# A change to a kernel

A Trainium2 kernel in raw Bass. Each change is traced through the code before it is run; then its result is given, and at the end why.

## The inputs

From the reference program:

~~~python
kernel_name = 'mk_xattn_seq_d1_seqx_r4_dbc7b7'
~~~

The reference program's inputs, by name, type and shape:

~~~text
x: float32 [16, 128, 320]
ctx_2048: float32 [16, 128, 512]
L0_xattn_to_q_w: float32 [320, 320]
L0_xattn_to_k_w: float32 [512, 320]
L0_xattn_to_v_w: float32 [512, 320]
L0_xattn_to_k_object_w: float32 [512, 320]
L0_xattn_to_v_object_w: float32 [512, 320]
L0_xattn_to_k_others_w: float32 [512, 320]
L0_xattn_to_v_others_w: float32 [512, 320]
L0_xattn_to_k_ip_w: float32 [512, 320]
L0_xattn_to_v_ip_w: float32 [512, 320]
L0_xattn_to_out_w: float32 [320, 320]
L0_xattn_to_out_b: float32 [320]
~~~

## The kernel

This version passes the check below. Parts that the changes do not touch are left out, as marked.

~~~python
from contextlib import ExitStack
import numpy as np
import concourse.bass as bass
from concourse import mybir
F32 = mybir.dt.float32
F32R = mybir.dt.float32r
BF16 = mybir.dt.bfloat16
ALU = mybir.AluOpType
ACT = mybir.ActivationFunctionType
AX_X = mybir.AxisListType.X
B, S, C, CA = 16, 128, 320, 512
H, HD = 20, 16
G = 4
N_TXT, N_OBJ, N_OTH = 77, 4, 4
N_IP = S - N_TXT - N_OBJ - N_OTH
N_BIG = N_TXT + N_IP
N_SML = N_OBJ
PAIRS = B // 2
T2 = 2 * S
SCALE = 1.0 / float(np.sqrt(HD))
KC = CA // 128
XC = [128, 128, C - 256]
HT = 4
NT = H // HT
SLOTS_Q = [0, 0, 0, 1, 1, 2]
SLOTS_K = [0, 1, 2, 0, 1, 0]
KS = 16 * len(SLOTS_Q)
HH = H // 2
MS = 3 * G
MR = MS * HH
TERMS_C = [(128, k, i, j) for k in range(2) for i, j in ((0, 0), (0, 1), (1, 0))] + [(128, 2, 0, 0), (XC[2], 2, 1, 0)]
OW = (G + 1) * HD
CHUNKS_01, CHUNK_2 = 0, 1
Q_ORDER, K_ORDER = (CHUNKS_01, CHUNK_2), (CHUNK_2, CHUNKS_01)
RELAY = 12 * 16
N_VDMA = 4 * 16
class Pair:
    def __init__(self, index, parity, use):
        self.i, self.par, self.use = index, parity, use
def pair(i):
    return Pair(i, i % 2, i // 2)
def build(nc, xT, xn, cM, cS, wq, wkt, wvt, wki, wvi, wko, wvo, wkh, wvh, wo, bo, ident_d, krow_d, ind_d, out):
    ctx = ExitStack()
    with ctx:
        def sb(name, shape, dt=F32):
            return ctx.enter_context(nc.sbuf_tensor(name, shape, dt))
        def ps(name, shape):
            return ctx.enter_context(nc.psum_tensor(name, shape, F32))
        def sem(name):
            return ctx.enter_context(nc.semaphore(name))
# ... lines 51 to 63 left out
        ident = sb("ident", [128, 128])
# ... lines 65 to 90 left out
        vs_dram = nc.dram_tensor("vs_dram", (PAIRS, 2, 2 * N_SML, C), F32, kind="Internal").ap()
# ... lines 92 to 97 left out
        og = wvs_then_og[:, :].rearrange("p (b h g d) -> p b h g d", b=2, h=H, g=G)
        os = vsm_then_os[:, :].rearrange("p (h y d) -> p h y d", h=H, y=2)
        on = wq_then_on[:, 0:2 * 3 * 128].rearrange("p (b n) -> p b n", b=2)
        oT = [sb(f"oT{k}", [128, 2, 3 - k, 128], F32R) for k in range(2)]
        res = wo_then_res[:, 0:2 * C].rearrange("p (b n) -> p b n", b=2)
        ps_s = [ps(f"ps_s{k}", [128, HT, S]) for k in range(2)]
        ps_t = [ps(f"ps_t{k}", [128, HT, S]) for k in range(2)]
        ps_o = [ps(f"ps_o{k}", [128, 512]) for k in range(2)]
        ps_p = [ps(f"ps_p{k}", [128, 512]) for k in range(2)]
        w_ks, w_vs, w_q, w_k, w_v, w_o = (sem(n) for n in ("w_ks", "w_vs", "w_q", "w_k", "w_v", "w_o"))
        consts, zeros, spread_in, krow_in = sem("consts"), sem("zeros"), sem("spread_in"), sem("krow_in")
        w_hi, w_lo, x_hi, x_lo, c_hi, c_lo = (sem(n) for n in ("w_hi", "w_lo", "x_hi", "x_lo", "c_hi", "c_lo"))
        x_in = [sem(f"x_in{p}") for p in range(2)]
        c_in = [sem(f"c_in{p}") for p in range(2)]
        xn_in = [sem(f"xn_in{b}") for b in range(2)]
        casts = sem("casts")
        q_done, k_done, v_done = sem("q_done"), sem("k_done"), sem("v_done")
        q_hi, k_hi, q_rest, k_rest = sem("q_hi"), sem("k_hi"), sem("q_rest"), sem("k_rest")
        q_mid, k_mid, k_small = sem("q_mid"), sem("k_mid"), sem("k_small")
        q_parts, k_parts = sem("q_parts"), sem("k_parts")
        q_st = [sem(f"q_st{p}") for p in range(2)]
        k_st = [sem(f"k_st{p}") for p in range(2)]
        v_put, vip_out = sem("v_put"), sem("vip_out")
        v_in = [sem(f"v_in{p}") for p in range(2)]
        s_done, s_max, m_chain, m_parts = sem("s_done"), sem("s_max"), sem("m_chain"), sem("m_parts")
        mt_done, mt_out, m_st = sem("mt_done"), sem("mt_out"), sem("m_st")
        t_done, t_exp, pv_done = sem("t_done"), sem("t_exp"), sem("pv_done")
        z_inv, o_norm, o_half, o_sum = sem("z_inv"), sem("o_norm"), sem("o_half"), sem("o_sum")
        ot_low, x_low2 = sem("ot_low"), sem("x_low2")
        ot_done, ot_out, out_done, xb_done, res_done = (
            sem(n) for n in ("ot_done", "ot_out", "out_done", "xb_done", "res_done"))
        stored = [sem(f"stored{b}") for b in range(2)]
        sm_k, sm_v, sm_hi, sm_rest, sm_mid, sm_parts, sm_vout, sm_dram = (
            sem(n) for n in ("sm_k", "sm_v", "sm_hi", "sm_rest", "sm_mid", "sm_parts", "sm_vout", "sm_dram"))
        block = ctx.enter_context(nc.Block())
        @block.sync
        def _(sp):
            xn_v = xn.rearrange("(p b q) n -> p b q n", b=2, q=S)
            out_v = out.rearrange("(p b q) n -> p b q n", b=2, q=S)
            def addresses(i, *tensors):
                if not isinstance(i, int):
                    for t in tensors:
                        sp.snap(i * (t.size() // t.shape[0]) * 4)
            def load_x_turned(i, p):
                sp.dma_start(xT_sb[:, p, :, :], xT[i].rearrange("(k p) t -> p k t", p=128)).then_inc(x_in[p], 16)
            def load_tokens(i, p):
                load_x_turned(i, p)
                sp.dma_start(cT_sb[:, p, :, :], cM[i].rearrange("(k p) t -> p k t", p=128)).then_inc(c_in[p], 16)
            def load_next(q):
                addresses(q.i, xT, cM)
                sp.wait_ge(v_done, 3 * (q.i - 1))
                load_tokens(q.i, q.par)
            def stack(q, parts, slots, to, part_done, done, order):
                for n, c in enumerate(order):
                    for part in range(3):
                        sp.wait_ge(part_done[part], 2 * q.i + 1 + n)
                        for slot in [k for k in range(len(slots)) if slots[k] == part]:
                            rows = slice(16 * slot, 16 * slot + 16)
                            if c == CHUNKS_01:
                                sp.dma_start(to[q.par][rows, 0:16, :], parts[:, part, 0:2, :]).then_inc(done[q.par], 16)
                            else:
                                sp.dma_start(to[q.par][rows, 16:H, :], parts[0:XC[2], part, 2, :]).then_inc(done[q.par], 16)
            kp_v = kp[:, :, :, :, :].rearrange("p a c b t -> p a c (b t)")
            def stack_q(q):
                stack(q, qp, SLOTS_Q, qst, (q_hi, q_mid, q_parts), q_st, Q_ORDER)
            def stack_k(q):
                sp.wait_ge(k_small, 2 * q.i + 1)
                stack(q, kp_v, SLOTS_K, kst, (k_hi, k_mid, k_parts), k_st, K_ORDER)
# ... lines 166 to 175 left out
            def load_x(a, b):
                sp.dma_start(xn_sb[:, b, :], xn_v[a, b]).then_inc(xn_in[b], 16)
            def store(a, b):
                sp.wait_ge(res_done, 2 * a + b + 1)
                sp.dma_start(out_v[a, b], res[:, b, :]).then_inc(stored[b], 16)
            def step(q, a, first=False):
                if a is not None:
                    if not first:
                        sp.wait_ge(xb_done, 2 * a - 1)
                    load_x(a, 0)
                if q is not None:
                    stack_k(q)
                    stack_q(q)
                if a is not None:
                    if not first:
                        store(a - 1, 1)
                        sp.wait_ge(xb_done, 2 * a)
                    load_x(a, 1)
                if q is not None:
                    if not (isinstance(q.i, int) and q.i < 2):
                        sp.wait_ge(pv_done, 2 * NT * (q.i - 1))
                    spread_v(q)
                if a is not None:
                    store(a, 0)
# ... lines 200 to 213 left out
            stack_q(pair(0))
            sp.dma_start(ident[:, :], ident_d).then_inc(consts, 16)
            sp.dma_start(krow_f[:, :], krow_d).then_inc(consts, 16)
            sp.dma_start(bias[:, :], bo.partition_broadcast(128)).then_inc(consts, 16)
# ... lines 218 to 248 left out
        def _(pe):
            def q_chunk(q, to, c):
                cols = slice(c * 128, c * 128 + XC[c])
                if isinstance(q.i, int) and q.i == 0:
                    terms = [(wq_sb[0:XC[k], k, cols], xT_sb[0:XC[k], q.par, k, :]) for k in range(3)]
                else:
                    terms = [(wq_h[i][0:rows, k, cols], xT_h[j][0:rows, k, :]) for rows, k, i, j in TERMS_C]
                for n, (w, x) in enumerate(terms):
                    mm = nc.tensor.matmul(to, w, x, start=(n == 0), stop=(n == len(terms) - 1))
                return mm
# ... lines 259 to 269 left out
            def project_q2(q):
                if not (isinstance(q.i, int) and q.i == 0):
                    pe.wait_ge(k_rest, 2 * q.i + 2)
                q_chunk(q, ps_p[1][0:XC[2], 0:T2], 2).then_inc(q_done, 1)
            def k_chunk(q, bank, at, c):
                w = XC[c]
                view = ps_p[bank][0:w, at:at + T2].rearrange("p (b t) -> p b t", b=2)
                for g, (t0, n) in enumerate(((0, N_TXT), (N_TXT, N_IP))):
                    rhs = cT_sb[:, q.par, :, 2 * t0:2 * (t0 + n)].rearrange("p k (b t) -> p k b t", b=2)
                    for k in range(KC):
                        mm = nc.tensor.matmul(view[:, :, t0:t0 + n], wk_sb[g][:, k, c * 128:c * 128 + w],
                                              rhs[:, k, :, :], start=(k == 0), stop=(k == KC - 1))
                return mm
            def project_k2(q):
                pe.wait_ge(c_in[q.par], 16 * (q.use + 1))
                if isinstance(q.i, int) and q.i == 0:
                    pe.wait_ge(q_rest, 1)
                else:
                    pe.wait_ge(vip_out, q.i)
                k_chunk(q, 0, 0, 2).then_inc(k_done, 1)
            def project_k01(q, c):
                if c == 0:
                    if isinstance(q.i, int) and q.i == 0:
                        pe.wait_ge(q_rest, 2)
                    else:
                        pe.wait_ge(v_put, 2 * q.i)
                    k_chunk(q, 1, 0, 0)
                else:
                    k_chunk(q, 1, T2, 1).then_inc(k_done, 1)
            def project_v(q, n, part=(0, 1)):
                if 0 in part:
                    if n < 2 and isinstance(q.i, int) and q.i == 0:
                        pe.wait_ge(k_rest, 1 + n)
                    elif n < 2:
                        pe.wait_ge(q_rest, 2 * q.i + 1 + n)
                    else:
                        pe.wait_ge(v_put, 2 * q.i + 1)
                    if n == 0 and not (isinstance(q.i, int) and q.i == 0):
                        pe.wait_ge(c_lo, q.i)
                t0, m = [(0, N_TXT), (N_TXT, N_TXT), (2 * N_TXT, 2 * N_IP)][n]
                if isinstance(q.i, int) and q.i == 0:
                    terms = [(cT_sb[:, 0, k, t0:t0 + m], wv_sb[n // 2][:, k, :]) for k in range(KC)]
                else:
                    terms = [(cT_h[i][:, k, t0:t0 + m], wv_h[n // 2][j][:, k, :])
                             for k in range(KC) for i, j in ((0, 0), (0, 1), (1, 0))]
                half = len(terms) // 2
                for i in range(half * part[0], half * (part[-1] + 1)):
                    mm = nc.tensor.matmul(ps_p[n % 2][0:m, 0:C], *terms[i], start=(i == 0), stop=(i == len(terms) - 1))
                if 1 in part:
                    mm.then_inc(v_done, 1)
            def score_tile(a, b, t, fresh):
                n = 2 * a.i + b
                if t >= 2:
                    pe.wait_ge(s_max, NT * n + t - 1)
                elif not fresh:
                    if t == 0:
                        pe.wait_ge(s_max, NT * n)
                    else:
                        pe.wait_ge(mt_out, n)
                for j in range(HT):
                    h = t * HT + j
                    mm = nc.tensor.matmul(ps_s[t % 2][:, j, :], qst[a.par][0:KS, h, b * S:(b + 1) * S],
                                          kst[a.par][0:KS, h, b * S:(b + 1) * S], start=True, stop=True)
                mm.then_inc(s_done, 1)
            def turn_maxima(a, b):
                n = 2 * a.i + b
                pe.wait_ge(m_parts, n + 1)
                for half in range(2):
                    mm = nc.tensor.matmul(ps_s[1][0:MR, half, :], mp[:, half, :, :, :].rearrange("p a g h -> p (a g h)"),
                                          identb[:, :], start=True, stop=True)
                mm.then_inc(mt_done, 1)
            def exp_tile(a, b, t, fresh, last=False):
                n = 2 * a.i + b
                bank = t_bank(b, 1 + t)
                if last and t < 2:
                    pe.wait_ge(t_exp, NT * n + t - 1)
                    if b == 0 and t == 0:
                        pe.wait_ge(res_done, n - 1)
                elif t >= 2:
                    pe.wait_ge(t_exp, NT * n + t - 1)
                elif not fresh:
                    if t == 1:
                        pe.wait_ge(ot_low, n)
                    elif not (first_pair(a) and b == 1):
                        pe.wait_ge(res_done, n - 1)
                if t == 0:
                    pe.wait_ge(m_st, 16 * (n + 1))
                for j in range(HT):
                    h = t * HT + j
                    mm = nc.tensor.matmul(ps_t[bank][:, j, :], kst[a.par][:, h, b * S:(b + 1) * S],
                                          qst[a.par][:, h, b * S:(b + 1) * S], start=True, stop=True)
                mm.then_inc(t_done, 1)
            def value_tile(a, b, t, fresh):
                n = 2 * a.i + b
                bank = (n0(b) + t) % 2
                if not (fresh and t < 2):
                    pe.wait_ge(o_norm, NT * n + t - 1)
                if t == 0:
                    pe.wait_ge(v_put, 2 * a.i + 1 + b)
                    pe.wait_ge(v_in[a.par], N_VDMA * (a.use + 1))
                pe.wait_ge(t_exp, NT * n + t + 1)
                for j in range(HT):
                    h = t * HT + j
                    mm = nc.tensor.matmul(ps_o[bank][:, j * OW:(j + 1) * OW], pT[:, t, j, :],
                                          vbd[:, a.par, b, :, h * HD:(h + 1) * HD], start=True, stop=True)
                mm.then_inc(pv_done, 1)
            def turn_heads(n, b, last=False):
                if last:
                    bank = ps_p[0][:, :]
                    if b == 1 or n == B:
                        pe.wait_ge(ot_low, n - 1)
                    else:
                        pe.wait_ge(vip_out, PAIRS)
                else:
                    bank = ps_t[t_bank(b, 0)][:, :, :].rearrange("p j t -> p (j t)")
                    pe.wait_ge(t_exp, NT * n)
                pe.wait_ge(o_sum, n)
                for c in range(3):
                    cols = slice(c * 128, (c + 1) * 128)
                    mm = nc.tensor.transpose(bank[:, cols], on[:, 1 - b, cols], ident[:, :])
                mm.then_inc(ot_done, 1)
            def output(n, b, last=False):
                bank = ps_p[1][:, :] if last else ps_t[t_bank(b, NT + 1)][:, :, :].rearrange("p j t -> p (j t)")
                if not last:
                    pe.wait_ge(t_exp, NT * n + NT - 1)
                elif b == 1 or n == B:
                    pe.wait_ge(res_done, n - 1)
                else:
                    pe.wait_ge(v_put, 2 * PAIRS)
                pe.wait_ge(ot_low, n)
                for m, (rows, k, i, j) in enumerate(TERMS_C):
                    mm = nc.tensor.matmul(bank[:, 0:C], oT[j][0:rows, 1 - b, k, :], wo_h[i][0:rows, k, :],
                                          start=(m == 0), stop=(m == len(TERMS_C) - 1))
                mm.then_inc(out_done, 1)
            def attend(a, b, fresh, nxt, nb):
                n = 2 * a.i + b
                if nxt is not None:
                    if nb == 0:
                        pe.wait_ge(q_st[nxt.par], RELAY * (nxt.use + 1))
                        pe.wait_ge(k_st[nxt.par], RELAY * (nxt.use + 1))
                    score_tile(nxt, nb, 0, False)
                    score_tile(nxt, nb, 1, False)
                for t in range(NT):
                    value_tile(a, b, t, fresh)
                    if t + 2 < NT:
                        exp_tile(a, b, t + 2, fresh)
                        if nxt is not None:
                            score_tile(nxt, nb, t + 2, False)
                if not fresh:
                    output(n, b)
                if nxt is not None:
                    turn_maxima(nxt, nb)
            def step(q, a, first=False, last=False):
                if first:
                    pe.wait_ge(q_st[0], RELAY)
                    pe.wait_ge(k_st[0], RELAY)
                    for t in range(2):
                        score_tile(a, 0, t, True)
                    project_k2(q)
                    for t in range(2, 4):
                        score_tile(a, 0, t, True)
                    project_k01(q, 0)
                    score_tile(a, 0, 4, True)
                    project_k01(q, 1)
                elif q is not None:
                    project_k2(q)
                    for c in range(2):
                        project_k01(q, c)
                if first:
                    pe.wait_ge(casts, 3)
                    turn_maxima(a, 0)
                    pe.wait_ge(w_lo, 4)
                    project_q01(q)
                    project_q2(q)
                    pe.wait_ge(krow_in, 32)
                    for t in range(2):
                        exp_tile(a, 0, t, True)
                    pe.wait_ge(spread_in, 64)
                    pe.wait_ge(consts, 48)
                else:
                    turn_heads(2 * a.i, 0)
                    exp_tile(a, 0, 0, False)
                    if q is not None:
                        project_q01(q)
                    exp_tile(a, 0, 1, False)
                    if q is not None:
                        project_q2(q)
                attend(a, 0, first, a, 1)
                if q is not None:
                    project_v(q, 0)
                    if not last:
                        project_v(q, 1)
                turn_heads(2 * a.i + 1, 1)
                if q is not None:
                    project_v(q, 2)
                for t in range(2):
                    exp_tile(a, 1, t, False)
                attend(a, 1, False, q, 0)
# ... lines 468 to 472 left out
            for g in range(2):
                for c in range(3):
# ... lines 475 to 477 left out
                    for k in range(KC):
                        mm = nc.tensor.matmul(view[:, :, g * N_SML:(g + 1) * N_SML],
                                              wks_sb[:, g, k, c * 128:c * 128 + w], rhs[:, k, :, :],
                                              start=(k == 0), stop=(k == KC - 1))
            mm.then_inc(sm_k, 1)
            pe.wait_ge(w_k, 32)
            project_k2(pair(0))
            for c in range(2):
                project_k01(pair(0), c)
            pe.wait_ge(w_vs, 32)
            for g in range(2):
                for k in range(KC):
                    mm = nc.tensor.matmul(ps_o[g][0:B * N_SML, 0:C], cS_sb[:, k, g * B * N_SML:(g + 1) * B * N_SML],
                                          wvs_sb[:, g, k, :], start=(k == 0), stop=(k == KC - 1))
                mm.then_inc(sm_v, 1)
            pe.wait_ge(w_v, 32)
            for n in range(3):
                project_v(pair(0), n)
            step(pair(1), pair(0), first=True)
            step(pair(2), pair(1))
            with pe.Fori(0, (PAIRS - 4) // 2) as j:
                step(Pair(3 + 2 * j, 1, 1 + j), Pair(2 + 2 * j, 0, 1 + j))
                step(Pair(4 + 2 * j, 0, 2 + j), Pair(3 + 2 * j, 1, 1 + j))
            step(pair(PAIRS - 1), pair(PAIRS - 2), last=True)
            a, n = pair(PAIRS - 1), B - 2
            score_tile(a, 1, 0, False)
            project_v(a, 1, part=(0,))
            score_tile(a, 1, 1, False)
            project_v(a, 1, part=(1,))
            for t in range(2, NT):
                score_tile(a, 1, t, False)
            turn_heads(n, 0, last=True)
            for t in range(2):
                exp_tile(a, 0, t, False, last=True)
            for b in range(2):
                for t in range(NT):
                    value_tile(a, b, t, False)
                    if t == 1 and b == 1:
                        turn_heads(n + 1, 1, last=True)
                    if t + 2 < NT:
                        exp_tile(a, b, t + 2, False)
                    if t == 1 and b == 0:
                        turn_maxima(a, 1)
                output(n + b, b, last=True)
                if b == 0:
                    for t in range(2):
                        exp_tile(a, 1, t, False, last=True)
            turn_heads(B, 0, last=True)
            output(B, 0, last=True)
        @block.scalar
        def _(act):
            def q_high(q, c):
                act.wait_ge(q_done, 2 * q.i + 1 + c)
                if c == 0:
                    if not (isinstance(q.i, int) and q.i == 0):
                        act.wait_ge(q_st[1 - q.par], RELAY * (q.use + q.par))
                    nc.scalar.activation(qp[:, 0, 0:2, :].rearrange("p c t -> p (c t)"), ps_p[0][:, :],
                                         ACT.Copy).then_inc(q_hi, 1)
                else:
                    nc.scalar.activation(qp[0:XC[2], 0, 2, :], ps_p[1][0:XC[2], 0:T2], ACT.Copy).then_inc(q_hi, 1)
            def k_small_out(q):
                if not (isinstance(q.i, int) and q.i == 0):
                    act.wait_ge(k_st[1 - q.par], RELAY * (q.use + q.par))
                small = ksm[:, :, :, :, :].rearrange("p a c (i b) r -> p i (a c) b r", b=2)
                nc.scalar.activation(kp[:, :, :, :, N_BIG:S].rearrange("p a c b r -> p (a c) b r"),
                                     small[:, q.i, :, :, :], ACT.Copy).then_inc(k_small, 2)
            def k_high(q, n):
                act.wait_ge(k_done, 2 * q.i + 1 + n)
                if K_ORDER[n] == CHUNKS_01:
                    src = ps_p[1][:, :].rearrange("p (m t) -> p m t", t=S)
                    dst = kp[:, 0, 0:2, :, :].rearrange("p c b t -> p (c b) t")
                    nc.scalar.activation(dst[:, :, 0:N_BIG], src[:, :, 0:N_BIG], ACT.Copy).then_inc(k_hi, 1)
                else:
                    src = ps_p[0][0:XC[2], 0:T2].rearrange("p (m t) -> p m t", t=S)
                    nc.scalar.activation(kp[0:XC[2], 0, 2, :, 0:N_BIG], src[:, :, 0:N_BIG], ACT.Copy).then_inc(k_hi, 1)
            def q_middle(q, c):
                act.wait_ge(q_rest, 2 * q.i + 1 + c)
                rows, cs = (128, slice(0, 2)) if c == 0 else (XC[2], slice(2, 3))
                nc.scalar.activation(qp[0:rows, 1, cs, :], qr[0:rows, cs, :], ACT.Copy).then_inc(q_mid, 1)
            def k_middle(q, n):
                act.wait_ge(k_rest, 2 * q.i + 1 + n)
                rows, cs = (128, slice(0, 2)) if K_ORDER[n] == CHUNKS_01 else (XC[2], slice(2, 3))
                nc.scalar.activation(kp[0:rows, 1, cs, :, 0:N_BIG].rearrange("p c b t -> p (c b) t"),
                                     kr[0:rows, cs, :, :].rearrange("p c b t -> p (c b) t"), ACT.Copy).then_inc(k_mid, 1)
            def v_text(q, b, last=False):
                act.wait_ge(v_done, 3 * q.i + (3 if last else 1 + b))
                nc.scalar.activation(vbd[0:N_TXT, q.par, b, 0, :], ps_p[b][0:N_TXT, 0:C], ACT.Copy).then_inc(v_put, 1)
            def v_image(q, last=False):
                act.wait_ge(v_done, 3 * q.i + (2 if last else 3))
                if not (isinstance(q.i, int) and q.i == 0):
                    act.wait_ge(v_in[1 - q.par], N_VDMA * (q.use + q.par))
                nc.scalar.activation(vip[:, :], ps_p[0][0:2 * N_IP, 0:C], ACT.Copy).then_inc(vip_out, 1)
            def heads_out(n, b, last=False):
                act.wait_ge(ot_done, n)
                flat = ps_p[0][:, :] if last else ps_t[t_bank(b, 0)][:, :, :].rearrange("p j t -> p (j t)")
                dst = oT[0][:, 1 - b, :, :].rearrange("p c t -> p (c t)")
                nc.scalar.activation(dst, flat[:, 0:384], ACT.Copy).then_inc(ot_out, 1)
            def maxima_out(a, b):
                n = 2 * a.i + b
                act.wait_ge(mt_done, n + 1)
                if not (first_pair(a) and b == 0):
                    act.wait_ge(m_st, 16 * n)
                nc.scalar.activation(mT[:, :, :], ps_s[1][0:MR, 0:2, :], ACT.Copy).then_inc(mt_out, 1)
                act.wait_ge(mt_out, n + 1)
                act.dma_start(qst[a.par][KS:KS + MS, :, b * S:(b + 1) * S],
                              mT[:, :, :].rearrange("p f q -> p (f q)")).then_inc(m_st, 16)
            def exponentials(a, b, t, fresh):
                n = 2 * a.i + b
                bank = t_bank(b, 1 + t)
                act.wait_ge(t_done, NT * n + t + 1)
                if not fresh:
                    act.wait_ge(pv_done, NT * (n - 1) + t + 1)
                nc.scalar.activation(pT[:, t, :, :], ps_t[bank][:, :, :], ACT.Exp, scale=SCALE)\
                  .then_inc(t_exp, 1)
            def high_halves(q):
                act.wait_ge(x_in[q.par], 16 * (q.use + 1))
                act.wait_ge(q_done, 2 * q.i)
                nc.scalar.activation(xT_h[0][:, :, :], xT_sb[:, q.par, :, :], ACT.Copy).then_inc(x_hi, 1)
            def high_context(q):
                act.wait_ge(c_in[q.par], 16 * (q.use + 1))
                act.wait_ge(v_done, 3 * q.i)
                nc.scalar.activation(cT_h[0][:, :, :], cT_sb[:, q.par, :, :], ACT.Copy).then_inc(c_hi, 1)
            def attend(a, b, fresh, nxt, nb, middle=None):
                for t in range(2, NT):
                    exponentials(a, b, t, fresh)
                    if t == 3 and middle is not None:
                        q_middle(middle, 1)
                if nxt is not None:
                    maxima_out(nxt, nb)
            def step(q, a, first=False, last=False):
                if q is not None:
                    if not first:
                        high_halves(q)
                        high_context(q)
                    k_small_out(q)
                    k_high(q, 0)
                    k_middle(q, 0)
                    k_high(q, 1)
                if not first:
                    heads_out(2 * a.i, 0)
                if q is not None:
                    k_middle(q, 1)
                if first:
                    maxima_out(a, 0)
                else:
                    exponentials(a, 0, 0, False)
                if q is not None:
                    q_high(q, 0)
                if not first:
                    exponentials(a, 0, 1, False)
                if q is not None:
                    q_middle(q, 0)
                    q_high(q, 1)
                if first:
                    for t in range(2):
                        exponentials(a, 0, t, True)
                attend(a, 0, first, a, 1, q)
                if q is not None:
                    v_text(q, 0)
                    if not last:
                        v_text(q, 1)
                heads_out(2 * a.i + 1, 1)
                exponentials(a, 1, 0, False)
                if q is not None:
                    v_image(q, last)
                exponentials(a, 1, 1, False)
                attend(a, 1, False, q, 0)
# ... lines 645 to 647 left out
            q_middle(pair(0), 1)
            nc.scalar.activation(wq_h[0][:, :, :], wq_sb[:, :, :], ACT.Copy).then_inc(w_hi, 1)
            act.wait_ge(sm_k, 1)
            small_k = ps_s[0][:, :, :].rearrange("p j t -> p (j t)")
            nc.scalar.activation(ksm[:, 0, :, :, :].rearrange("p c b r -> p (c b r)"), small_k[:, 0:384],
                                 ACT.Copy).then_inc(sm_hi, 1)
            act.wait_ge(sm_parts, 1)
            k_small_out(pair(0))
            k_high(pair(0), 0)
            k_middle(pair(0), 0)
            k_high(pair(0), 1)
            k_middle(pair(0), 1)
            act.wait_ge(w_v, 32)
            for g in range(2):
                nc.scalar.activation(wv_h[g][0][:, :, :], wv_sb[g][:, :, :], ACT.Copy).then_inc(w_hi, 1)
            act.wait_ge(w_o, 16)
            nc.scalar.activation(wo_h[0][:, :, :], wo_sb[:, :, :], ACT.Copy).then_inc(w_hi, 1)
            for g in range(2):
                act.wait_ge(sm_v, g + 1)
                nc.scalar.activation(vsm[:, g, :], ps_o[g][0:B * N_SML, 0:C], ACT.Copy).then_inc(sm_vout, 1)
            act.wait_ge(zeros, 1)
            v_text(pair(0), 0)
            v_text(pair(0), 1)
            v_image(pair(0))
            high_halves(pair(1))
            high_context(pair(1))
            step(pair(1), pair(0), first=True)
            step(pair(2), pair(1))
            with act.Fori(0, (PAIRS - 4) // 2) as j:
                step(Pair(3 + 2 * j, 1, 1 + j), Pair(2 + 2 * j, 0, 1 + j))
                step(Pair(4 + 2 * j, 0, 2 + j), Pair(3 + 2 * j, 1, 1 + j))
            step(pair(PAIRS - 1), pair(PAIRS - 2), last=True)
            a = pair(PAIRS - 1)
            v_text(a, 1, last=True)
            heads_out(B - 2, 0, last=True)
            for b in range(2):
                for t in range(NT):
                    if t == 4 and b == 0:
                        maxima_out(a, 1)
                    if t == 3 and b == 1:
                        heads_out(B - 1, 1, last=True)
                    exponentials(a, b, t, False)
            heads_out(B, 0, last=True)
        @block.vector
        def _(dve):
            def q_low(q, c):
                dve.wait_ge(q_hi, 2 * q.i + 1 + c)
                if not (isinstance(q.i, int) and q.i == 0):
                    dve.wait_ge(q_parts, 2 * q.i)
                if c == 0:
                    nc.vector.tensor_tensor(qr[:, 0:2, :].rearrange("p c t -> p (c t)"), ps_p[0][:, :],
                                            qp[:, 0, 0:2, :].rearrange("p c t -> p (c t)"), ALU.subtract).then_inc(q_rest, 1)
                else:
                    nc.vector.tensor_tensor(qr[0:XC[2], 2, :], ps_p[1][0:XC[2], 0:T2], qp[0:XC[2], 0, 2, :],
                                            ALU.subtract).then_inc(q_rest, 1)
            def k_low(q, n):
                dve.wait_ge(k_hi, 2 * q.i + 1 + n)
                if not (isinstance(q.i, int) and q.i == 0):
                    dve.wait_ge(k_parts, 2 * q.i)
                if K_ORDER[n] == CHUNKS_01:
                    src = ps_p[1][:, :].rearrange("p (m t) -> p m t", t=S)
                    hi = kp[:, 0, 0:2, :, :].rearrange("p c b t -> p (c b) t")
                    dst = kr[:, 0:2, :, :].rearrange("p c b t -> p (c b) t")
                    nc.vector.tensor_tensor(dst, src[:, :, 0:N_BIG], hi[:, :, 0:N_BIG], ALU.subtract).then_inc(k_rest, 1)
                else:
                    src = ps_p[0][0:XC[2], 0:T2].rearrange("p (m t) -> p m t", t=S)
                    nc.vector.tensor_tensor(kr[0:XC[2], 2, :, :], src[:, :, 0:N_BIG], kp[0:XC[2], 0, 2, :, 0:N_BIG],
                                            ALU.subtract).then_inc(k_rest, 1)
            def maxima(a, b, t, fresh):
                n = 2 * a.i + b
                dve.wait_ge(s_done, NT * n + t + 1)
                if t == 0 and not fresh:
                    dve.wait_ge(m_parts, n)
                src, hs = ps_s[t % 2], slice(t * HT, (t + 1) * HT)
                nc.vector.tensor_reduce(nm[:, hs, 0:1], src[:, :, 0:N_TXT], AX_X, ALU.max, negate=True)
                nc.vector.tensor_reduce(nm[:, hs, 1:2], src[:, :, N_TXT:N_BIG], AX_X, ALU.max, negate=True)
            def maxima_small(t):
                src, hs = ps_s[t % 2], slice(t * HT, (t + 1) * HT)
                nc.vector.tensor_reduce(nm[:, hs, 2:4], src[:, :, N_BIG:S].rearrange("p j (g t) -> p j g t", g=2),
                                        AX_X, ALU.max, negate=True).then_inc(s_max, 1)
            def split_maxima(a, b, link):
                n = 2 * a.i + b
                nm_v = nm[:, :, :].rearrange("p (h f) g -> p f g h", f=2)
                if link == 0:
                    dve.wait_ge(s_max, NT * (n + 1))
                    nc.vector.tensor_copy(mp[:, :, 0, :, :], nm_v).then_inc(m_chain, 1)
                elif link == 1:
                    dve.wait_ge(m_chain, 3 * n + 1)
                    nc.vector.tensor_tensor(nmr[:, :, :, :], nm_v, mp[:, :, 0, :, :], ALU.subtract).then_inc(m_chain, 1)
                elif link == 2:
                    dve.wait_ge(m_chain, 3 * n + 2)
                    nc.vector.tensor_copy(mp[:, :, 1, :, :], nmr[:, :, :, :]).then_inc(m_chain, 1)
                else:
                    dve.wait_ge(m_chain, 3 * n + 3)
                    nc.vector.tensor_tensor(mp[:, :, 2, :, :], nmr[:, :, :, :], mp[:, :, 1, :, :], ALU.subtract).then_inc(m_parts, 1)
            def heads_of(bank):
                return ps_o[bank][:, 0:HT * OW].rearrange("p (j w) -> p j w", w=OW)
            def invert(a, b, t):
                n = 2 * a.i + b
                bank = (n0(b) + t) % 2
                dve.wait_ge(pv_done, NT * n + t + 1)
                nc.vector.reciprocal(rz[:, bank, :, :], heads_of(bank)[:, :, G * HD:G * HD + G]).then_inc(z_inv, 1)
            def normalise(a, b, t, fresh):
                n = 2 * a.i + b
                bank = (n0(b) + t) % 2
                if t == 0 and not fresh and not (first_pair(a) and b == 1):
                    dve.wait_ge(o_sum, n - 1)
                dve.wait_ge(z_inv, NT * n + t + 1)
                nc.vector.tensor_tensor(og[:, b, t * HT:(t + 1) * HT, :, :].rearrange("p j g d -> p (j g) d"),
                                        heads_of(bank)[:, :, 0:G * HD].rearrange("p j (g d) -> p j g d", g=G),
                                        rz[:, bank, :, :].rearrange("p j (g o) -> p j g o", o=1).to_broadcast([128, HT, G, HD]),
                                        ALU.mult).then_inc(o_norm, 1)
            def x_low(q):
                low = slice(XC[2], 128)
                dve.wait_ge(x_hi, q.i)
                nc.vector.tensor_tensor(xT_h[0][low, 2, :], xT_sb[low, q.par, 2, :],
                                        xT_h[0][low, 2, :].bitcast(F32), ALU.subtract).then_inc(x_low2, 1)
            def heads_low(n, b, last=False):
                dve.wait_ge(ot_out, n)
                flat = ps_p[0][:, :] if last else ps_t[t_bank(b, 0)][:, :, :].rearrange("p j t -> p (j t)")
                low = slice(XC[2], 128)
                nc.vector.tensor_tensor(oT[1][:, 1 - b, :, :].rearrange("p c t -> p (c t)"), flat[:, 0:256],
                                        oT[0][:, 1 - b, 0:2, :].rearrange("p c t -> p (c t)").bitcast(F32), ALU.subtract)
                nc.vector.tensor_tensor(oT[0][low, 1 - b, 2, :], flat[low, 256:384],
                                        oT[0][low, 1 - b, 2, :].bitcast(F32), ALU.subtract).then_inc(ot_low, 1)
            def result(n, b, last=False):
                dve.wait_ge(out_done, n)
                dve.wait_ge(xb_done, n)
                flat = ps_p[1][:, :] if last else ps_t[t_bank(b, NT + 1)][:, :, :].rearrange("p j t -> p (j t)")
                nc.vector.tensor_tensor(res[:, 1 - b, :], flat[:, 0:C], xb[:, 1 - b, :], ALU.add).then_inc(res_done, 1)
            def attend(a, b, fresh, nxt, nb, low=None):
                if nxt is not None:
                    maxima(nxt, nb, 0, False)
                    maxima_small(0)
                for t in range(NT):
                    ahead = nxt is not None and t + 1 < NT
                    if ahead:
                        maxima(nxt, nb, t + 1, False)
                    tail = nxt is not None and t == NT - 2
                    invert(a, b, t)
                    if ahead:
                        maxima_small(t + 1)
                    if tail:
                        split_maxima(nxt, nb, 0)
                    normalise(a, b, t, fresh)
                    if t == 1 and low is not None:
                        q_low(low, 1)
# ... lines 795 to 797 left out
                if not fresh:
                    if b == 1 and not first_pair(a):
                        dve.wait_ge(stored[0], 16 * a.i)
                    if b == 0 and not second_pair(a):
                        dve.wait_ge(stored[1], 16 * (a.i - 1))
                    result(2 * a.i + b, b)
            def step(q, a, first=False):
                if q is not None:
                    x_low(q)
                    if first:
                        for t in range(NT):
                            maxima(a, 0, t, True)
                            maxima_small(t)
                        for link in range(4):
                            split_maxima(a, 0, link)
                    for c in range(2):
                        k_low(q, c)
                if not first:
                    heads_low(2 * a.i, 0)
                if q is not None:
                    q_low(q, 0)
                attend(a, 0, first, a, 1, q)
                heads_low(2 * a.i + 1, 1)
                attend(a, 1, False, q, 0)
            small_k = ps_s[0][:, :, :].rearrange("p j t -> p (j t)")
            nc.vector.memset(small_k, 0.0).then_inc(casts, 1)
            for c in range(2):
                q_low(pair(0), c)
            dve.wait_ge(sm_hi, 1)
            nc.vector.tensor_tensor(ksr.rearrange("p c b r -> p (c b r)"), small_k[:, 0:384],
                                    ksm[:, 0, :, :, :].rearrange("p c b r -> p (c b r)"), ALU.subtract).then_inc(sm_rest, 1)
            dve.wait_ge(sm_rest, 1)
            nc.vector.tensor_copy(ksm[:, 1, :, :, :], ksr).then_inc(sm_mid, 1)
            dve.wait_ge(sm_mid, 1)
            nc.vector.tensor_tensor(ksm[:, 2, :, :, :], ksr, ksm[:, 1, :, :, :], ALU.subtract).then_inc(sm_parts, 1)
            for c in range(2):
                k_low(pair(0), c)
            dve.wait_ge(w_hi, 4)
            for full, halves in ((wq_sb, wq_h), (wo_sb, wo_h)):
                nc.vector.tensor_tensor(halves[1][:, :, :], full[:, :, :], halves[0][:, :, :].bitcast(F32),
                                        ALU.subtract).then_inc(w_lo, 1)
            for g in range(2):
                nc.vector.tensor_tensor(wv_h[g][1][:, :, :], wv_sb[g][:, :, :], wv_h[g][0][:, :, :].bitcast(F32),
                                        ALU.subtract).then_inc(w_lo, 1)
            dve.wait_ge(consts, 48)
            nc.vector.tensor_copy(identb[:, :], ident[:, :]).then_inc(casts, 1)
            nc.vector.tensor_copy(krow[:, :], krow_f[:, :]).then_inc(casts, 1)
            step(pair(1), pair(0), first=True)
            step(pair(2), pair(1))
            step(pair(3), pair(2))
            with dve.Fori(0, (PAIRS - 4) // 2) as j:
                step(Pair(4 + 2 * j, 0, 2 + j), Pair(3 + 2 * j, 1, 1 + j))
                step(Pair(5 + 2 * j, 1, 2 + j), Pair(4 + 2 * j, 0, 2 + j))
            a = pair(PAIRS - 1)
            for t in range(NT):
                maxima(a, 1, t, False)
                maxima_small(t)
            heads_low(B - 2, 0, last=True)
            for b in range(2):
                for t in range(NT):
                    if t == 0 and b == 0:
                        split_maxima(a, 1, 0)
                        split_maxima(a, 1, 1)
                    invert(a, b, t)
                    if t == 0 and b == 0:
                        split_maxima(a, 1, 2)
                    normalise(a, b, t, False)
                    if t == 0 and b == 0:
                        split_maxima(a, 1, 3)
                    if t == 1 and b == 1:
                        heads_low(B - 1, 1, last=True)
                dve.wait_ge(stored[1 - b], 16 * (PAIRS - 2 + b))
                result(B - 2 + b, b, last=True)
            heads_low(B, 0, last=True)
            dve.wait_ge(stored[1], 16 * (PAIRS - 1))
            result(B, 0, last=True)
        @block.gpsimd
        def _(pool):
            def sum_groups(n, b):
                pool.wait_ge(o_norm, NT * (n + 1))
                g_v = og[:, b, :, :, :].rearrange("p h (x y) d -> p h x (y d)", x=2)
                s_v = os[:, :, :, :].rearrange("p h y d -> p h (y d)")
                nc.gpsimd.tensor_tensor(s_v, g_v[:, :, 0, :], g_v[:, :, 1, :], ALU.add).then_inc(o_half, 1)
                pool.wait_ge(o_half, n + 1)
                nc.gpsimd.tensor_tensor(on[:, b, 0:C].rearrange("p (h d) -> p h d", d=HD), os[:, :, 0, :], os[:, :, 1, :],
                                        ALU.add)
                nc.gpsimd.tensor_tensor(on[:, b, C:384].rearrange("p (h d) -> p h d", d=HD), os[:, 16:H, 0, :],
                                        os[:, 16:H, 1, :], ALU.add).then_inc(o_sum, 1)
            def add_bias(a, b):
                pool.wait_ge(xn_in[b], 16 * (a + 1))
                nc.gpsimd.tensor_tensor(xb[:, b, :], xn_sb[:, b, :], bias[:, :], ALU.add).then_inc(xb_done, 1)
            def q_split(q, c):
                rows, cs = (128, slice(0, 2)) if c == 0 else (XC[2], slice(2, 3))
                pool.wait_ge(q_mid, 2 * q.i + 1 + c)
                nc.gpsimd.tensor_tensor(qp[0:rows, 2, cs, :], qr[0:rows, cs, :], qp[0:rows, 1, cs, :],
                                        ALU.subtract).then_inc(q_parts, 1)
            def k_split(q):
                for n in range(2):
                    rows, cs = (128, slice(0, 2)) if K_ORDER[n] == CHUNKS_01 else (XC[2], slice(2, 3))
                    def view(x):
                        return x.rearrange("p c b t -> p (c b) t")
                    rest = view(kr[0:rows, cs, :, :])
                    mid = view(kp[0:rows, 1, cs, :, 0:N_BIG])
                    pool.wait_ge(k_mid, 2 * q.i + 1 + n)
                    nc.gpsimd.tensor_tensor(view(kp[0:rows, 2, cs, :, 0:N_BIG]), rest, mid, ALU.subtract).then_inc(k_parts, 1)
            def low_halves(q):
                pool.wait_ge(x_hi, q.i)
                nc.gpsimd.tensor_tensor(xT_h[1][:, :, :], xT_sb[:, q.par, 0:2, :],
                                        xT_h[0][:, 0:2, :].bitcast(F32), ALU.subtract).then_inc(x_lo, 1)
            def low_context(q):
                pool.wait_ge(c_hi, q.i)
                nc.gpsimd.tensor_tensor(cT_h[1][:, :, :], cT_sb[:, q.par, :, :], cT_h[0][:, :, :].bitcast(F32),
                                        ALU.subtract).then_inc(c_lo, 1)
            def finish(a, b):
                n = 2 * a.i + b - 1
                if not (first_pair(a) or (second_pair(a) and b == 0)):
                    pool.wait_ge(ot_done, n - 1)
                    pool.wait_ge(res_done, n - 1)
                sum_groups(n, 1 - b)
                add_bias(a.i - (1 - b), 1 - b)
            def step(q, a, first=False):
                if not first:
                    finish(a, 0)
                if q is not None:
                    low_halves(q)
                    k_split(q)
                    low_context(q)
                    q_split(q, 0)
                    q_split(q, 1)
                finish(a, 1)
            nc.gpsimd.memset(vbd[:, :, :, 0:G, :].rearrange("p q b g n -> p (q b) (g n)"), 0.0).then_inc(zeros, 1)
            for c in range(2):
                q_split(pair(0), c)
            k_split(pair(0))
            pool.wait_ge(consts, 48)
            pool.wait_ge(sm_dram, 32)
            step(pair(1), pair(0), first=True)
            step(pair(2), pair(1))
            step(pair(3), pair(2))
            with pool.Fori(0, (PAIRS - 4) // 2) as j:
                step(Pair(4 + 2 * j, 0, 2 + j), Pair(3 + 2 * j, 1, 1 + j))
                step(Pair(5 + 2 * j, 1, 2 + j), Pair(4 + 2 * j, 0, 2 + j))
            step(None, pair(PAIRS - 1))
            pool.wait_ge(ot_done, B - 2)
            sum_groups(B - 1, 1)
            pool.wait_ge(res_done, B - 2)
            add_bias(PAIRS - 1, 1)
def t_bank(b, position):
    return (b * (NT + 2) + position) % 2
def n0(b):
    return b * NT
def first_pair(a):
    return isinstance(a.i, int) and a.i == 0
def second_pair(a):
    return isinstance(a.i, int) and a.i == 1
def kernel(**inputs):
    import concourse.bacc as _bacc
    from concourse.bass_utils import run_bass_kernel_spmd as _run
    x = np.asarray(inputs["x"])
    ctx = np.asarray(inputs["ctx_2048"])
    w = {k: np.asarray(v) for k, v in inputs.items() if k.startswith("L0_xattn_")}
    p = "L0_xattn_to_"
    cols = [(2 * h + c) * HD + d for c in range(2) for d in range(HD) for h in range(8)]
    cols += [(16 + h) * HD + d for d in range(HD) for h in range(H - 16)]
    def twice(a):
        return np.ascontiguousarray(np.concatenate([a, a[..., 256:C, :]], axis=-2))
# ... lines 964 to 987 left out
    for name, a in arrays.items():
        args.append(nc.dram_tensor("in_" + name, a.shape, F32, kind="ExternalInput").ap())
    out = nc.dram_tensor("out_0", (B * S, C), F32, kind="ExternalOutput").ap()
# ... lines 991 to 994 left out
~~~

## The check

Each version is built for the chip and then run in the instruction-level simulator with its race detector on. The run must end, and the outputs must be finite and agree with the reference within bounds. A version can fail by a data race, a semaphore race, a deadlock, NaN or inf, wrong values, a read of memory that it has not written, or a refusal by the build. The simulator fills memory that was never written with NaN and refuses most reads of bytes that still belong to an earlier tile.

## Change 1, to the kernel above

~~~diff
--- before.py
+++ after.py
@@ -123,7 +123,7 @@
         mt_done, mt_out, m_st = sem("mt_done"), sem("mt_out"), sem("m_st")
         t_done, t_exp, pv_done = sem("t_done"), sem("t_exp"), sem("pv_done")
         z_inv, o_norm, o_half, o_sum = sem("z_inv"), sem("o_norm"), sem("o_half"), sem("o_sum")
-        ot_low, x_low2 = sem("ot_low"), sem("x_low2")
+        ot_low, x_low2, o_tail = sem("ot_low"), sem("x_low2"), sem("o_tail")
         ot_done, ot_out, out_done, xb_done, res_done = (
             sem(n) for n in ("ot_done", "ot_out", "out_done", "xb_done", "res_done"))
         stored = [sem(f"stored{b}") for b in range(2)]
@@ -376,7 +376,7 @@
             def turn_heads(n, b, last=False):
                 if last:
                     bank = ps_p[0][:, :]
-                    if b == 1 or n == B:
+                    if b == 1:
                         pe.wait_ge(ot_low, n - 1)
                     else:
                         pe.wait_ge(vip_out, PAIRS)
@@ -388,6 +388,14 @@
                     cols = slice(c * 128, (c + 1) * 128)
                     mm = nc.tensor.transpose(bank[:, cols], on[:, 1 - b, cols], ident[:, :])
                 mm.then_inc(ot_done, 1)
+            def turn_heads_tail(c):
+                if c == 0:
+                    pe.wait_ge(ot_low, B - 1)
+                pe.wait_ge(o_tail, (2, 4, 6)[c])
+                cols = slice(c * 128, (c + 1) * 128)
+                mm = nc.tensor.transpose(ps_p[0][:, cols], on[:, 1, cols], ident[:, :])
+                if c > 0:
+                    mm.then_inc(ot_done, 1)
             def output(n, b, last=False):
                 bank = ps_p[1][:, :] if last else ps_t[t_bank(b, NT + 1)][:, :, :].rearrange("p j t -> p (j t)")
                 if not last:
@@ -398,6 +406,8 @@
                     pe.wait_ge(v_put, 2 * PAIRS)
                 pe.wait_ge(ot_low, n)
                 for m, (rows, k, i, j) in enumerate(TERMS_C):
+                    if last and n == B and k == 2 and TERMS_C[m - 1][1] == 1:
+                        pe.wait_ge(ot_low, B + 1)
                     mm = nc.tensor.matmul(bank[:, 0:C], oT[j][0:rows, 1 - b, k, :], wo_h[i][0:rows, k, :],
                                           start=(m == 0), stop=(m == len(TERMS_C) - 1))
                 mm.then_inc(out_done, 1)
@@ -504,16 +514,19 @@
             project_v(a, 1, part=(0,))
             score_tile(a, 1, 1, False)
             project_v(a, 1, part=(1,))
-            for t in range(2, NT):
+            for t in range(2, NT - 1):
                 score_tile(a, 1, t, False)
             turn_heads(n, 0, last=True)
             for t in range(2):
                 exp_tile(a, 0, t, False, last=True)
+            score_tile(a, 1, NT - 1, False)
             for b in range(2):
                 for t in range(NT):
                     value_tile(a, b, t, False)
                     if t == 1 and b == 1:
                         turn_heads(n + 1, 1, last=True)
+                    if t == NT - 1 and b == 1:
+                        turn_heads_tail(0)
                     if t + 2 < NT:
                         exp_tile(a, b, t + 2, False)
                     if t == 1 and b == 0:
@@ -522,7 +535,8 @@
                 if b == 0:
                     for t in range(2):
                         exp_tile(a, 1, t, False, last=True)
-            turn_heads(B, 0, last=True)
+            for c in range(1, 3):
+                turn_heads_tail(c)
             output(B, 0, last=True)
         @block.scalar
         def _(act):
@@ -687,7 +701,10 @@
                     if t == 3 and b == 1:
                         heads_out(B - 1, 1, last=True)
                     exponentials(a, b, t, False)
-            heads_out(B, 0, last=True)
+            for k, (c, w) in enumerate(((0, 2), (2, 1))):
+                act.wait_ge(ot_done, B + k)
+                nc.scalar.activation(oT[0][:, 1, c:c + w, :].rearrange("p c t -> p (c t)"),
+                                     ps_p[0][:, c * 128:(c + w) * 128], ACT.Copy).then_inc(ot_out, 1)
         @block.vector
         def _(dve):
             def q_low(q, c):
@@ -770,6 +787,15 @@
                                         oT[0][:, 1 - b, 0:2, :].rearrange("p c t -> p (c t)").bitcast(F32), ALU.subtract)
                 nc.vector.tensor_tensor(oT[0][low, 1 - b, 2, :], flat[low, 256:384],
                                         oT[0][low, 1 - b, 2, :].bitcast(F32), ALU.subtract).then_inc(ot_low, 1)
+            def sum_tail(t):
+                heads = slice(t * HT, (t + 1) * HT)
+                if t == 0:
+                    dve.wait_ge(ot_done, B - 2)
+                dve.wait_ge(o_norm, NT * (B - 1) + t + 1)
+                for at in (t * HT,) if t < NT - 1 else (t * HT, H):
+                    nc.vector.tensor_reduce(on[:, 1, at * HD:(at + HT) * HD].rearrange("p (h d) -> p h d", d=HD),
+                                            og[:, 1, heads, :, :].rearrange("p h g d -> p h d g"), AX_X, ALU.add)\
+                      .then_inc(o_tail, 1)
             def result(n, b, last=False):
                 dve.wait_ge(out_done, n)
                 dve.wait_ge(xb_done, n)
@@ -864,11 +890,19 @@
                     normalise(a, b, t, False)
                     if t == 0 and b == 0:
                         split_maxima(a, 1, 3)
+                    if b == 1:
+                        sum_tail(t)
                     if t == 1 and b == 1:
                         heads_low(B - 1, 1, last=True)
                 dve.wait_ge(stored[1 - b], 16 * (PAIRS - 2 + b))
                 result(B - 2 + b, b, last=True)
-            heads_low(B, 0, last=True)
+            dve.wait_ge(ot_out, B)
+            nc.vector.tensor_tensor(oT[1][:, 1, :, :].rearrange("p c t -> p (c t)"), ps_p[0][:, 0:256],
+                                    oT[0][:, 1, 0:2, :].rearrange("p c t -> p (c t)").bitcast(F32),
+                                    ALU.subtract).then_inc(ot_low, 1)
+            dve.wait_ge(ot_out, B + 1)
+            nc.vector.tensor_tensor(oT[0][XC[2]:128, 1, 2, :], ps_p[0][XC[2]:128, 256:384],
+                                    oT[0][XC[2]:128, 1, 2, :].bitcast(F32), ALU.subtract).then_inc(ot_low, 1)
             dve.wait_ge(stored[1], 16 * (PAIRS - 1))
             result(B, 0, last=True)
         @block.gpsimd
@@ -938,8 +972,6 @@
                 step(Pair(4 + 2 * j, 0, 2 + j), Pair(3 + 2 * j, 1, 1 + j))
                 step(Pair(5 + 2 * j, 1, 2 + j), Pair(4 + 2 * j, 0, 2 + j))
             step(None, pair(PAIRS - 1))
-            pool.wait_ge(ot_done, B - 2)
-            sum_groups(B - 1, 1)
             pool.wait_ge(res_done, B - 2)
             add_bias(PAIRS - 1, 1)
 def t_bank(b, position):
~~~

### Trace

1. The diff, in order.
- A new semaphore `o_tail`.
- `turn_heads` drops its `n == B` case.
- `turn_heads_tail(c)` transposes one 128-column chunk of `on[:, 1]` into `ps_p[0]`, with `ot_done` raised for c = 1 and 2.
- `output(16)` gains a wait `ot_low >= 17` before its k = 2 terms.
- PE moves `score_tile(a, 1, 4)` behind two `exp_tile` calls, puts tail chunk 0 after `value_tile(a, 1, 4)`, and chunks 1 and 2 after `output(15)`.
- ACT splits the last `heads_out` into columns 0:256 and 256:384.
- DVE gains `sum_tail(t)`, and splits the last `heads_low`.
- Pool loses `sum_groups(15, 1)` and its `ot_done` wait.

2. Constants: B = 16, PAIRS = 8, NT = 5, HT = 4, HD = 16, C = 320. `turn_heads(n)` leaves `ot_done` at n, so it stands at 14 after `turn_heads(14, 0)` and 15 after `turn_heads(15, 1)`. Chunk 1 makes 16 and chunk 2 makes 17. ACT waits for `B + k`, which is 16 then 17. The counts agree.

3. Does the moved score tile deadlock? DVE first runs all five `maxima(a, 1, t)`, so it cannot reach `heads_low(14)` until `s_done` is 80. The instructions PE now issues before that are `turn_heads(14, 0)`, waiting on `vip_out` 8 and `o_sum` 14, and two `exp_tile`, waiting on `t_exp` 69 and 70, `res_done` 13 and `m_st` 240. Pool's `sum_groups(13)` needs `o_norm` 70, `ot_done` 12 and `res_done` 12, all from image 13 or earlier. `res_done` 13 comes from DVE's `attend` of pair 6, b = 1. None depends on `s_done` 80. The score tile itself waits for `s_max` 78, given by t = 3. There is no cycle.

4. Does `sum_tail` read and write in order? It reads `og[:, 1, heads]` after `o_norm >= 75 + t + 1`, which covers its own normalise on the same engine, as the Trainium skill's VectorE page requires for a same-engine read-after-write. It writes `on[:, 1]`, last read by `turn_heads(14, 0)`, which transposes `on[:, 1 - 0]`. The wait `ot_done >= 14` at t = 0 covers that read, and PE's earlier `o_sum` 14 covers Pool's last write of it.

5. Are its shapes complete? t = 0 writes columns 0:64, t = 1 64:128, t = 2 128:192, t = 3 192:256. t = 4 writes 256:320 and, with `at = H = 20`, 320:384. That second copy holds heads 16 to 19, as the removed `on[:, b, C:384]` add did. `o_tail` is 1, 2, 3, 4, then 6, so the thresholds `(2, 4, 6)` name whole chunks. The four-group sum has output [128, 4, 16] over an input [128, 4, 16, 4], reduced on the innermost axis. No element is left unwritten.

6. What went with the removed Pool block? `o_sum` now ends at 15. The remaining waits are `turn_heads(15)` for 15 and `normalise` for at most 14. `add_bias(7, 1)` keeps `res_done >= 14`, which is `result(14, 0)`, the last reader of `xb[:, 1]`. `xb_done` still reaches 16 for `result(16)`. That closes. The sync queue's closing lines are left out.

7. Is chunk 0 free to overwrite `ps_p[0]`? `turn_heads_tail(0)` waits for `ot_low >= 15`, from `heads_low(15, 1)`, which itself waited for `ot_out` 15. Both readers of the previous transposes are finished. DVE reaches `heads_low(15)` after `sum_tail(1)`. ACT's `heads_out(15)` needs only `ot_done` 15, issued by PE at t = 1. No cycle arises.

8. Are the `oT` slots safe? ACT writes `oT[0][:, 1]` after `ot_done` 16. `output(14)`, its last reader, precedes chunk 1 in PE order, and the TensorE page states that matmuls complete in program order. `output(16)` waits for `ot_low` 16 for its first six terms (k = 0, 1). At m = 6 `TERMS_C[5][1]` is 1, so 17 is awaited before chunk 2 is read. DVE's two writes raise 16 and 17, each behind the matching `ot_out`. Values are right.

9. What protects `ps_p[0]` as a bank in the tail? `ps("ps_p0", [128, 512])` in float32 is 2 KiB a partition, exactly one bank. Chunks 0 and 1 cover columns 0:256, and `if c > 0: mm.then_inc(ot_done, 1)` signals 16 after chunk 1. ACT then may run `activation(... ps_p[0][:, 0:256] ...)`. PE's next instruction is chunk 2's transpose into `ps_p[0][:, 256:384]`, and its only wait is `o_tail >= 6`. That is a DVE count from `sum_tail(4)`, and this ACT read does not feed it. So a PE write and an ACT read of the same bank, in all four quadrants, are unordered.

10. Do disjoint columns excuse this? The Trainium skill's PSUM page says no: two engines at once in one bank and quadrant raise a collision even at disjoint columns, and reads against reads count.

11. A second pair follows. After ACT's first copy, `ot_out` is 16 and DVE reads `ps_p[0][:, 0:256]`. ACT's second copy waits only for `ot_done >= 17`, then reads `ps_p[0][:, 256:384]`. If chunk 2 is done by then, ACT and DVE start on the bank together. If chunk 2 is late, its PE write may instead fall on the ACT or DVE read. No line separates either pair.

12. Is that tolerated elsewhere in the printed code? `q_low` follows `q_hi`, `k_low` follows `k_hi`, `heads_low` follows `ot_out`, and PE returns to a bank only after its readers' counts. The old tail had one `ot_done`, one `ot_out`, one `ot_low`, so each engine held the bank alone. The split removed that. The last `output` uses `ps_p[1]` and waits, through `ot_low` 16, for DVE's `ot_out` wait, while `result(15)` precedes that DVE instruction, so that bank stays ordered.

13. Weighing: addressing, counts, sums and waits for bytes all hold, and no deadlock appears. The fault is bank sharing of `ps_p[0]`: first PE chunk 2 against ACT's 0:256 copy, then ACT against DVE. It is unordered on every schedule, though the first pair overlaps only on some timings. The forecast is a data race through a PSUM bank conflict. The remaining doubt is whether the detector judges by bank or by bytes, since no bytes overlap.

Verdict before the run: it fails with a data race (chance of passing: 33 in 100).

### Result

The version failed with a data race.

~~~text
PsumBankConflict: PSUM bank conflict (core 0): PE WRITE(ps_p0) and the earlier Activation READ(ps_p0) both use PSUM bank 6, partitions 0-31, and nothing orders them: the earlier instruction is Activation instruction #245 and engine PE is only synchronized with Activation instructions through #244.
Prior Instruction I-3035 : ACT Activation wait:S[ot_done]>=16 out=[dt.float32r@oT0_set+384:[[768, 128], [1, 256]]] in=[dt.float32@ps_p0_set:[[512, 128], [1, 256]], 0, 1, 0] func=ActivationFunctionType.Copy  update:S[ot_out]++1
Current Instruction I-2410 :  PE Matmult wait:S[o_tail]>=6 out=[dt.float32@ps_p0_set+256:[[512, 128], [1, 128]]] in=[dt.float32@ident_set:[[128, 128], [1, 128]], dt.float32@wq_then_on_set+640:[[960, 128], [1, 128]]] start_tensor_calc=True stop_tensor_calc=True is_transpose=True tile_size=(128, 128) tile_position=(0, 0)  update:S[ot_done]++1
~~~

## Trying a fix

Step 9 found it: I-2410 is chunk 2, waiting only for `o_tail` 6, against I-3035, the first ACT copy, in `ps_p0`. Moving chunk 2 and both its readers to `ps_o[0]` also separates step 11's pair; `o_tail` 6 already covers that bank's readers.

~~~diff
--- before.py
+++ after.py
@@ -394,5 +394,5 @@
                 pe.wait_ge(o_tail, (2, 4, 6)[c])
                 cols = slice(c * 128, (c + 1) * 128)
-                mm = nc.tensor.transpose(ps_p[0][:, cols], on[:, 1, cols], ident[:, :])
+                mm = nc.tensor.transpose((ps_p[0], ps_p[0], ps_o[0])[c][:, cols], on[:, 1, cols], ident[:, :])
                 if c > 0:
                     mm.then_inc(ot_done, 1)
@@ -705,5 +705,5 @@
                 act.wait_ge(ot_done, B + k)
                 nc.scalar.activation(oT[0][:, 1, c:c + w, :].rearrange("p c t -> p (c t)"),
-                                     ps_p[0][:, c * 128:(c + w) * 128], ACT.Copy).then_inc(ot_out, 1)
+                                     (ps_p[0], ps_o[0])[k][:, c * 128:(c + w) * 128], ACT.Copy).then_inc(ot_out, 1)
         @block.vector
         def _(dve):
@@ -902,5 +902,5 @@
                                     ALU.subtract).then_inc(ot_low, 1)
             dve.wait_ge(ot_out, B + 1)
-            nc.vector.tensor_tensor(oT[0][XC[2]:128, 1, 2, :], ps_p[0][XC[2]:128, 256:384],
+            nc.vector.tensor_tensor(oT[0][XC[2]:128, 1, 2, :], ps_o[0][XC[2]:128, 256:384],
                                     oT[0][XC[2]:128, 1, 2, :].bitcast(F32), ALU.subtract).then_inc(ot_low, 1)
             dve.wait_ge(stored[1], 16 * (PAIRS - 1))
~~~

`sum_tail(4)` waits for `o_norm` 80, so `o_tail` 6 puts chunk 2 after every DVE read of `ps_o[0]`. ACT and DVE then use `ps_p[0]` for chunks 0 and 1 and `ps_o[0]` for chunk 2, each bank handed over by `ot_done` and `ot_out`. Counts and space stay unchanged. The risk is a second fault in the rest of the tail that the first message hid, but its printed waits close. Chance of passing: 91 in 100.

The patched version passed the check.

The run confirms that the three hunks together pass; it tested none of them alone, and the patched version was not run on a chip. The patch cures the fault: chunk 2 and its readers leave the contested bank. No wait is added, so no overlap and no part of the change is given up. Another place is a wait: `ot_low` 16 before chunk 2, with all pieces left in `ps_p[0]`. DVE raises that count after its read of 0:256, which itself follows ACT's first copy, and ACT's second copy follows chunk 2 through `ot_done` 17, so both pairs of steps 9 and 11 would be ordered. A wait for `ot_out` 16 there would not be enough, since DVE's read of 0:256 starts on that same count and could meet chunk 2's write. This version was not run.

## Why change 1 failed

Between two engines, PSUM must be ordered by bank and quadrant, not by bytes; the Trainium skill's PSUM page gives that rule. Before the change, one `ot_done` after all three chunks, then one ACT copy, then DVE's subtractions passed the bank from engine to engine.

A chip could be harmed too when the accesses overlap: the error is `PSUM_COLLISION`, and colliding reads mostly return wrong data.

The trace in hindsight. The forecast was right. Step 9 decided it, with step 10 supplying the rule.

One step holds a false detail. Step 3 says `s_max` 78 is "given by t = 3". For image 15 the count after tile t is 75 + t + 1, so 78 comes from t = 2, the earlier user of `ps_s[0]`; t = 3 gives 79. The no-cycle conclusion stands.

The result settles step 13's doubt: the detector judges by bank and partitions, not bytes. Step 11's second pair, ACT's 256:384 read against DVE's 0:256 read, is absent from the patched version, since the second copy now reads `ps_o[0]`. That pair was not reported by the run.

To carry over. When one PSUM evacuation is split so that a consumer starts early, check whether the producer's next write and the other readers still land in the same bank and quadrants; disjoint columns do not separate engines, so each piece needs a bank or quadrants of its own, or a wait on the earlier readers.
